# Moving the GCN degree normalisation (deg^-1/2) from the end of the last layer's projection phase into the middle of it, on ScalarE and VectorE

A Trainium2 kernel in raw Bass, reviewed for correctness before it was run.

## The reference

~~~python
import numpy as np
import jax
import jax.numpy as jnp
def _softmax(x, axis=-1):
    return jax.nn.softmax(x, axis=axis)
def _gelu(x):
    return jax.nn.gelu(x, approximate=True)
def _silu(x):
    return jax.nn.silu(x)
def _sigmoid(x):
    return jax.nn.sigmoid(x)
def _layernorm(x, axis=-1, eps=1e-05):
    m = jnp.mean(x, axis=axis, keepdims=True)
    v = jnp.var(x, axis=axis, keepdims=True)
    return (x - m) / jnp.sqrt(v + eps)
def _scatter_add(tgt, idx, src, axis=0):
    return tgt.at[idx].add(src)
def _segment_sum(src, seg, n):
    return jax.ops.segment_sum(src, seg, n)
kernel_name = 'mk_gnn_preln_d2_gnn_r8_460af6'
def setup_inputs(seed: int=0):
    np.random.seed(seed)
    _w = jnp.asarray
    def _rec_inputs():
        import jax
        import jax.numpy as jnp
        _gk = jax.random.key(seed)
        x = -0.0002949 + 1 * jax.random.normal(jax.random.fold_in(_gk, 1), (1250, 512), jnp.float32)
        _s = jax.random.randint(jax.random.fold_in(_gk, 2), (10000,), 0, 1250, jnp.int32)
        _d = jax.random.randint(jax.random.fold_in(_gk, 3), (10000,), 0, 1250, jnp.int32)
        _loop = jnp.arange(1250, dtype=jnp.int32)
        src = jnp.concatenate([_s, _d, _loop])
        dst = jnp.concatenate([_d, _s, _loop])
        _o = jnp.argsort(dst, stable=True)
        src = src[_o]
        dst = dst[_o]
        node_vec1 = jax.random.uniform(jax.random.fold_in(_gk, 12), (1250, 1), jnp.float32, 0.0, 0.999957)
        return (x, src, dst, node_vec1)
    x, src, dst, node_vec1 = _rec_inputs()
    def _L0_gnn_setup():
        import jax, jax.numpy as jnp
        import numpy as np
        N_NODES = 40962
        LATENT_DIM = 512
        N_EDGES = 81924
        NUM_BLOCKS = 4
        NUM_HEADS = 4
        NUM_FREQ = 32
        BASE_PERIOD = 16
        NOISE_EMB_DIM = 16
        EPS = 1e-05
        def _cond_layer_norm(x, cond, sw, sb, bw, bb):
            mu = jnp.mean(x, axis=-1, keepdims=True)
            var = jnp.var(x, axis=-1, keepdims=True)
            xn = (x - mu) * jax.lax.rsqrt(var + EPS)
            scale = cond @ sw + sb
            bias = cond @ bw + bb
            return xn * (1.0 + scale) + bias
        def _sparse_attention(x, src, dst, wq, bq, wk, bk, wv, bv, wo, bo):
            N, D = x.shape
            H, Dh = (NUM_HEADS, D // NUM_HEADS)
            q = (x @ wq + bq).reshape(N, H, Dh) * Dh ** (-0.5)
            k = (x @ wk + bk).reshape(N, H, Dh)
            v = (x @ wv + bv).reshape(N, H, Dh)
            scores = jnp.einsum('ehd,ehd->eh', q[src], k[dst])
            smax = jax.ops.segment_max(scores, src, num_segments=N)
            ex = jnp.exp(scores - smax[src])
            denom = jax.ops.segment_sum(ex, src, num_segments=N)
            attn = ex / denom[src]
            out = jax.ops.segment_sum(attn[:, :, None] * v[dst], src, num_segments=N)
            return out.reshape(N, D) @ wo + bo
        def _forward(x, edge_index, noise_levels, f_w1, f_b1, f_w2, f_b2, s1_w, s1_b, b1_w, b1_b, wq, bq, wk, bk, wv, bv, wo, bo, s2_w, s2_b, b2_w, b2_b, m_w1, m_b1, m_w2, m_b2):
            src, dst = (edge_index[0], edge_index[1])
            freqs = jnp.arange(1, NUM_FREQ + 1, dtype=x.dtype) * (2.0 * np.pi / BASE_PERIOD)
            ph = noise_levels * freqs
            emb = jnp.concatenate([jnp.sin(ph), jnp.cos(ph)], axis=-1)
            cond = jax.nn.silu(emb @ f_w1 + f_b1) @ f_w2 + f_b2
            for i in range(NUM_BLOCKS):
                y = _cond_layer_norm(x, cond, s1_w[i], s1_b[i], b1_w[i], b1_b[i])
                y = _sparse_attention(y, src, dst, wq[i], bq[i], wk[i], bk[i], wv[i], bv[i], wo[i], bo[i])
                x = x + y
                y = _cond_layer_norm(x, cond, s2_w[i], s2_b[i], b2_w[i], b2_b[i])
                y = jax.nn.relu(y @ m_w1[i] + m_b1[i]) @ m_w2[i] + m_b2[i]
                x = x + y
            return x
        key = jax.random.key(seed)
        ks = jax.random.split(key, 20)
        def w(k, shape, s=0.02):
            return jax.random.normal(k, shape, dtype=jnp.float32) * s
        D, B, C = (LATENT_DIM, NUM_BLOCKS, NOISE_EMB_DIM)
        z = lambda *s: jnp.zeros(s, jnp.float32)
        return {'latent_mesh_nodes': jax.random.normal(ks[0], (N_NODES, D), dtype=jnp.float32), 'edge_index': jax.random.randint(ks[1], (2, N_EDGES), 0, N_NODES, dtype=jnp.int32), 'noise_levels': jax.random.uniform(ks[2], (N_NODES, 1), dtype=jnp.float32), 'f_w1': w(ks[3], (2 * NUM_FREQ, C)), 'f_b1': z(C), 'f_w2': w(ks[4], (C, C)), 'f_b2': z(C), 's1_w': w(ks[5], (B, C, D)), 's1_b': z(B, D), 'b1_w': w(ks[6], (B, C, D)), 'b1_b': z(B, D), 'wq': w(ks[7], (B, D, D)), 'bq': z(B, D), 'wk': w(ks[8], (B, D, D)), 'bk': z(B, D), 'wv': w(ks[9], (B, D, D)), 'bv': z(B, D), 'wo': w(ks[10], (B, D, D)), 'bo': z(B, D), 's2_w': w(ks[11], (B, C, D)), 's2_b': z(B, D), 'b2_w': w(ks[12], (B, C, D)), 'b2_b': z(B, D), 'm_w1': w(ks[13], (B, D, D)), 'm_b1': z(B, D), 'm_w2': w(ks[14], (B, D, D)), 'm_b2': z(B, D)}
    _L0_gnn_all = _L0_gnn_setup()
    _L0_gnn_in = {k: v for k, v in _L0_gnn_all.items() if k in ('f_w1', 'f_b1', 'f_w2', 'f_b2', 's1_w', 's1_b', 'b1_w', 'b1_b', 'wq', 'bq', 'wk', 'bk', 'wv', 'bv', 'wo', 'bo', 's2_w', 's2_b', 'b2_w', 'b2_b', 'm_w1', 'm_b1', 'm_w2', 'm_b2')}
    del _L0_gnn_all
    def _L1_gnn_setup():
        import jax, jax.numpy as jnp
        import numpy as np
        N, E, D = (6250, 18750, 512)
        def _gcn_conv(x, src, dst, W, b, n):
            h = x @ W
            deg = jax.ops.segment_sum(jnp.ones_like(dst, dtype=x.dtype), dst, num_segments=n)
            dis = jnp.where(deg > 0, jax.lax.rsqrt(jnp.maximum(deg, 1.0)), 0.0)
            norm = dis[src] * dis[dst]
            msg = h[src] * norm[:, None]
            out = jax.ops.segment_sum(msg, dst, num_segments=n)
            return out + b
        key = jax.random.key(seed)
        k = jax.random.split(key, 6)
        x = jax.random.normal(k[0], (N, D), dtype=jnp.float32)
        edge_index = jax.random.randint(k[1], (2, E), 0, N, dtype=jnp.int64)
        s = 1.0 / np.sqrt(D)
        W1 = jax.random.uniform(k[2], (D, D), dtype=jnp.float32, minval=-s, maxval=s)
        b1 = jnp.zeros((D,), dtype=jnp.float32)
        W2 = jax.random.uniform(k[3], (D, D), dtype=jnp.float32, minval=-s, maxval=s)
        b2 = jnp.zeros((D,), dtype=jnp.float32)
        return {'x': x, 'edge_index': edge_index, 'W1': W1, 'b1': b1, 'W2': W2, 'b2': b2}
    _L1_gnn_all = _L1_gnn_setup()
    _L1_gnn_in = {k: v for k, v in _L1_gnn_all.items() if k in ('W1', 'b1', 'W2', 'b2')}
    del _L1_gnn_all
    return {'x': x, 'src': src, 'dst': dst, 'node_vec1': node_vec1, 'L0_gnn_f_w1': _L0_gnn_in['f_w1'], 'L0_gnn_f_b1': _L0_gnn_in['f_b1'], 'L0_gnn_f_w2': _L0_gnn_in['f_w2'], 'L0_gnn_f_b2': _L0_gnn_in['f_b2'], 'L0_gnn_s1_w': _L0_gnn_in['s1_w'], 'L0_gnn_s1_b': _L0_gnn_in['s1_b'], 'L0_gnn_b1_w': _L0_gnn_in['b1_w'], 'L0_gnn_b1_b': _L0_gnn_in['b1_b'], 'L0_gnn_wq': _L0_gnn_in['wq'], 'L0_gnn_bq': _L0_gnn_in['bq'], 'L0_gnn_wk': _L0_gnn_in['wk'], 'L0_gnn_bk': _L0_gnn_in['bk'], 'L0_gnn_wv': _L0_gnn_in['wv'], 'L0_gnn_bv': _L0_gnn_in['bv'], 'L0_gnn_wo': _L0_gnn_in['wo'], 'L0_gnn_bo': _L0_gnn_in['bo'], 'L0_gnn_s2_w': _L0_gnn_in['s2_w'], 'L0_gnn_s2_b': _L0_gnn_in['s2_b'], 'L0_gnn_b2_w': _L0_gnn_in['b2_w'], 'L0_gnn_b2_b': _L0_gnn_in['b2_b'], 'L0_gnn_m_w1': _L0_gnn_in['m_w1'], 'L0_gnn_m_b1': _L0_gnn_in['m_b1'], 'L0_gnn_m_w2': _L0_gnn_in['m_w2'], 'L0_gnn_m_b2': _L0_gnn_in['m_b2'], 'L1_gnn_W1': _L1_gnn_in['W1'], 'L1_gnn_b1': _L1_gnn_in['b1'], 'L1_gnn_W2': _L1_gnn_in['W2'], 'L1_gnn_b2': _L1_gnn_in['b2']}
def reference(x, src, dst, node_vec1, L0_gnn_f_w1, L0_gnn_f_b1, L0_gnn_f_w2, L0_gnn_f_b2, L0_gnn_s1_w, L0_gnn_s1_b, L0_gnn_b1_w, L0_gnn_b1_b, L0_gnn_wq, L0_gnn_bq, L0_gnn_wk, L0_gnn_bk, L0_gnn_wv, L0_gnn_bv, L0_gnn_wo, L0_gnn_bo, L0_gnn_s2_w, L0_gnn_s2_b, L0_gnn_b2_w, L0_gnn_b2_b, L0_gnn_m_w1, L0_gnn_m_b1, L0_gnn_m_w2, L0_gnn_m_b2, L1_gnn_W1, L1_gnn_b1, L1_gnn_W2, L1_gnn_b2):
    import jax
    import jax.numpy as jnp
    def _L0_gnn_ref(latent_mesh_nodes, edge_index, noise_levels, f_w1, f_b1, f_w2, f_b2, s1_w, s1_b, b1_w, b1_b, wq, bq, wk, bk, wv, bv, wo, bo, s2_w, s2_b, b2_w, b2_b, m_w1, m_b1, m_w2, m_b2):
        import jax, jax.numpy as jnp
        import numpy as np
        N_NODES = 40962
        LATENT_DIM = 512
        N_EDGES = 81924
        NUM_BLOCKS = 4
        NUM_HEADS = 4
        NUM_FREQ = 32
        BASE_PERIOD = 16
        NOISE_EMB_DIM = 16
        EPS = 1e-05
        def _cond_layer_norm(x, cond, sw, sb, bw, bb):
            mu = jnp.mean(x, axis=-1, keepdims=True)
            var = jnp.var(x, axis=-1, keepdims=True)
            xn = (x - mu) * jax.lax.rsqrt(var + EPS)
            scale = cond @ sw + sb
            bias = cond @ bw + bb
            return xn * (1.0 + scale) + bias
        def _sparse_attention(x, src, dst, wq, bq, wk, bk, wv, bv, wo, bo):
            N, D = x.shape
            H, Dh = (NUM_HEADS, D // NUM_HEADS)
            q = (x @ wq + bq).reshape(N, H, Dh) * Dh ** (-0.5)
            k = (x @ wk + bk).reshape(N, H, Dh)
            v = (x @ wv + bv).reshape(N, H, Dh)
            scores = jnp.einsum('ehd,ehd->eh', q[src], k[dst])
            smax = jax.ops.segment_max(scores, src, num_segments=N)
            ex = jnp.exp(scores - smax[src])
            denom = jax.ops.segment_sum(ex, src, num_segments=N)
            attn = ex / denom[src]
            out = jax.ops.segment_sum(attn[:, :, None] * v[dst], src, num_segments=N)
            return out.reshape(N, D) @ wo + bo
        def _forward(x, edge_index, noise_levels, f_w1, f_b1, f_w2, f_b2, s1_w, s1_b, b1_w, b1_b, wq, bq, wk, bk, wv, bv, wo, bo, s2_w, s2_b, b2_w, b2_b, m_w1, m_b1, m_w2, m_b2):
            src, dst = (edge_index[0], edge_index[1])
            freqs = jnp.arange(1, NUM_FREQ + 1, dtype=x.dtype) * (2.0 * np.pi / BASE_PERIOD)
            ph = noise_levels * freqs
            emb = jnp.concatenate([jnp.sin(ph), jnp.cos(ph)], axis=-1)
            cond = jax.nn.silu(emb @ f_w1 + f_b1) @ f_w2 + f_b2
            for i in range(NUM_BLOCKS):
                y = _cond_layer_norm(x, cond, s1_w[i], s1_b[i], b1_w[i], b1_b[i])
                y = _sparse_attention(y, src, dst, wq[i], bq[i], wk[i], bk[i], wv[i], bv[i], wo[i], bo[i])
                x = x + y
                y = _cond_layer_norm(x, cond, s2_w[i], s2_b[i], b2_w[i], b2_b[i])
                y = jax.nn.relu(y @ m_w1[i] + m_b1[i]) @ m_w2[i] + m_b2[i]
                x = x + y
            return x
        return _forward(latent_mesh_nodes, edge_index, noise_levels, f_w1, f_b1, f_w2, f_b2, s1_w, s1_b, b1_w, b1_b, wq, bq, wk, bk, wv, bv, wo, bo, s2_w, s2_b, b2_w, b2_b, m_w1, m_b1, m_w2, m_b2)
    def _L1_gnn_ref(x, edge_index, W1, b1, W2, b2):
        import jax, jax.numpy as jnp
        import numpy as np
        N, E, D = (6250, 18750, 512)
        def _gcn_conv(x, src, dst, W, b, n):
            h = x @ W
            deg = jax.ops.segment_sum(jnp.ones_like(dst, dtype=x.dtype), dst, num_segments=n)
            dis = jnp.where(deg > 0, jax.lax.rsqrt(jnp.maximum(deg, 1.0)), 0.0)
            norm = dis[src] * dis[dst]
            msg = h[src] * norm[:, None]
            out = jax.ops.segment_sum(msg, dst, num_segments=n)
            return out + b
        n = x.shape[0]
        loops = jnp.arange(n, dtype=edge_index.dtype)
        src = jnp.concatenate([edge_index[0], loops])
        dst = jnp.concatenate([edge_index[1], loops])
        h = _gcn_conv(x, src, dst, W1, b1, n)
        h = jax.nn.relu(h)
        return _gcn_conv(h, src, dst, W2, b2, n)
    edge_index = jnp.stack([src, dst])
    h = jnp.maximum(_layernorm(x, axis=-1), 0.0)
    x = x + _L0_gnn_ref(h, edge_index, node_vec1, L0_gnn_f_w1, L0_gnn_f_b1, L0_gnn_f_w2, L0_gnn_f_b2, L0_gnn_s1_w, L0_gnn_s1_b, L0_gnn_b1_w, L0_gnn_b1_b, L0_gnn_wq, L0_gnn_bq, L0_gnn_wk, L0_gnn_bk, L0_gnn_wv, L0_gnn_bv, L0_gnn_wo, L0_gnn_bo, L0_gnn_s2_w, L0_gnn_s2_b, L0_gnn_b2_w, L0_gnn_b2_b, L0_gnn_m_w1, L0_gnn_m_b1, L0_gnn_m_w2, L0_gnn_m_b2)
    h = jnp.maximum(_layernorm(x, axis=-1), 0.0)
    x = x + _L1_gnn_ref(h, edge_index, L1_gnn_W1, L1_gnn_b1, L1_gnn_W2, L1_gnn_b2)
    return x
_drawn_inputs = setup_inputs
def setup_inputs(seed=0):
    import zlib
    import numpy as np
    out = dict(_drawn_inputs(seed))
    spreads = {'L0_gnn_f_b1': (0.0, 0.8),
     'L0_gnn_f_b2': (0.0, 0.8),
     'L0_gnn_s1_b': (0.0, 0.744),
     'L0_gnn_b1_b': (0.0, 0.289),
     'L0_gnn_bq': (0.0, 0.8),
     'L0_gnn_bk': (0.0, 0.8),
     'L0_gnn_bv': (0.0, 0.1),
     'L0_gnn_bo': (0.0, 0.1),
     'L0_gnn_s2_b': (0.0, 0.45),
     'L0_gnn_b2_b': (0.0, 0.432),
     'L0_gnn_m_b1': (0.0, 0.1),
     'L0_gnn_m_b2': (0.0, 0.1),
     'L1_gnn_b1': (0.0, 0.341),
     'L1_gnn_b2': (0.0, 0.1)}
    factors = {'node_vec1': 8.0,
     'L0_gnn_f_w1': 8.0,
     'L0_gnn_f_w2': 8.0,
     'L0_gnn_s1_w': 8.0,
     'L0_gnn_b1_w': 8.0,
     'L0_gnn_wq': 4.653,
     'L0_gnn_wk': 4.522,
     'L0_gnn_s2_w': 8.0,
     'L0_gnn_b2_w': 8.0}
    for name, (base, spread) in spreads.items():
        noise = np.random.default_rng([zlib.crc32(name.encode()), seed]).standard_normal(out[name].shape)
        drawn = base * np.exp(spread * noise) if base else spread * noise
        out[name] = jnp.asarray(drawn.astype(out[name].dtype))
    for name, factor in factors.items():
        out[name] = (out[name] * factor).astype(out[name].dtype)
    return out
~~~

## The kernel before

This version passed the check below.

Parts that the change does not touch are left out, as marked.

~~~python
from contextlib import ExitStack
import concourse.bass as bass
from concourse import mybir
ALU = mybir.AluOpType
ACT = mybir.ActivationFunctionType
F32 = mybir.dt.float32
F32R = mybir.dt.float32r
F16 = mybir.dt.float16
BF16 = mybir.dt.bfloat16
I32 = mybir.dt.int32
AX_X = mybir.AxisListType.X
N = 1250
D = 512
E = 21250
L = 4
H = 4
DH = D // H
C = 16
NFREQ = 32
T = 125
NT = N // T
W = 2 * T
NC = NT // 2
KD = D // 128
EC = E // T
TRIO = 3
ECP = EC + TRIO
KC = 96
UNITS = 2 * H
PROJECTED = [1, 2, 3, 4, 0]
EPS = 1e-5
SCALE = DH ** -0.5
LN_AT = 1e-19
BIG = 1e38
FLOOR = 1e30
MAGIC = 1.5 * 2.0 ** 23
COLS = [(0, 512), (512, 1024), (1024, N)]
PIECES = [(0, 4), (4, 8), (8, NT)]
AHEAD = 2
AHEAD_OF = "sb y yT yTp zC v_e ct ct_t ct_e ttr Te zB k_e Tp q_st qg wa vt".split()
LOW_ROWS = 112
def build(nc, x, src, dst, node_vec1, f_w1, f_b1, f_w2, f_b2, s1_w, s1_b, b1_w, b1_b, wq, bq, wk, bk, wv, bv,
          wo, bo, s2_w, s2_b, b2_w, b2_b, m_w1, m_b1, m_w2, m_b2, g_W1, g_b1, g_W2, g_b2, out):
    counts_dram = nc.dram_tensor("counts_scratch", [N, N], F32, kind="Internal").ap()
    q_dram = nc.dram_tensor("q_scratch", [NC, 128, KD * W], F32, kind="Internal").ap()
    bias_dram = nc.dram_tensor("edge_bias_scratch", [N, N], F32, kind="Internal").ap()
    with ExitStack() as ctx:
# ... lines 48 to 60 left out
        def sem(name):
            return ctx.enter_context(nc.semaphore(name))
# ... lines 63 to 65 left out
        V = place("V", [T, 2, NT, D], F32R, r_kv + 2 * 4 * KD * N)
        pbuf = sb("pbuf", [T, 2 * N])
        P = pbuf[:, :].rearrange("p (b n) -> p b n", b=2)
# ... lines 69 to 71 left out
        PT = place("PT", [T, 2, 2, NT, W], F32R, r_pt)
        wa = place("wa", [128, 3, 2, KD, D], F32R, r_pt)
        WV, WK, WQ = (wa[:, i] for i in range(3))
# ... lines 75 to 78 left out
        WO = wm[:, 0]
        WOS = place("WOS", [128, 2, KD, D], F32R, r_wm)
# ... lines 81 to 192 left out
        ps = ctx.enter_context(nc.psum_tensor("ps", [128, 8, 512], F32))
        psf = ps[:, :, :].rearrange("p b n -> p (b n)")
        ACC = (0, 1536)
# ... lines 196 to 200 left out
        CONSTS = 16
        EARLY_CONSTS = 8
# ... lines 203 to 218 left out
        def _(sp):
# ... lines 220 to 291 left out
            def layer(l, last, first=False):
# ... lines 293 to 318 left out
                with sp.Fori(0, NC - 1) as g:
                    G = l * NC + g
# ... lines 321 to 364 left out
        def _(pool):
# ... lines 366 to 437 left out
            def q_head(l, g_, h):
                G = l * NC + g_
                if isinstance(g_, int) and g_ == 0:
                    pool.wait_ge(s["q_e"], KD * NC * l + KD * (NC - 1) + h + 1)
                else:
# ... lines 443 to 493 left out
            def layer(l, last):
# ... lines 495 to 501 left out
                with pool.Fori(0, NC - 1) as g_:
                    G = l * NC + g_
# ... lines 504 to 512 left out
                for c in range(NC):
                    h_low(l, c, (0, 1))
                    if c + 2 < NC:
                        cond_chunk(2 * NC * l + NC + c + 2, c + 2)
                    elif c + 2 == NC and not last:
                        split_ln(2 * l + 2)
                        cond_chunk(2 * NC * (l + 1), PROJECTED[0])
                    h_low(l, c, (2, 3))
                    if c + 1 < NC:
                        mlp_bias(l, c + 1)
                    if last and c > 0:
                        add_x(c - 1)
                    if c == 1:
                        pool.wait_ge(s["wmS"], 2 * l + 2)
                    if 0 < c < 4 and not (last and c > 1):
                        split_wa(wa_raw, l + 1, c - 1, 0 if last else 3 - c, 32 if last else 64, KD)
            for i in range(2):
# ... lines 530 to 536 left out
        def _(act):
# ... lines 538 to 555 left out
                    act.wait_ge(s[f"cnt_out{t % 2}"], 32 * (t // 2))
                for p, (a, b) in enumerate(PIECES):
                    act.wait_ge(s["ct_t"], AHEAD + (t * 3 + p + 1))
                    sc.activation(cblk[t % 2][:, a:b, :], ps_q[0:T, p % 2, 0:(b - a) * T].rearrange("p (t n) -> p t n", n=T),
                                  ACT.Copy).then_inc(s["ct_e"], 1)
            def bias_halves(i):
                act.wait_ge(s[f"c_ld{i % 2}"], 32 * (i // 2 + 1))
                if i >= 2:
                    act.wait_ge(s[f"bst_out{i % 2}"], 32 * (i // 2))
                sc.activation(b_rows[i % 2][:, :], c_rows[i % 2][:, :], ACT.Ln, bias=ln_at[:, :]).then_inc(s["bln"], 1)
                act.wait_ge(s["bln"], i + 1)
                sc.activation(c_rows[i % 2][:, :], c_rows[i % 2][:, :], ACT.Relu, bias=big[:, :], scale=-BIG).then_inc(s["bmask"], 1)
            def split_wa_hi():
                act.wait_ge(s["ldA"], 64)
                for i in (2, 1, 0):
                    sc.activation(wa[:, i, 0], wm[:, i], ACT.Copy).then_inc(s["wa_hi"], 1)
            def node_relu():
                act.wait_ge(s["i_st"], 2)
                sc.activation(dis_a[:, :], mv_all[:, :, 1], ACT.Ln, bias=eps[:, :]).then_inc(s["i_st"], 1)
                act.wait_ge(s["i_st"], 3)
                sc.activation(dis0[:, :], dis_a[:, :], ACT.Exp, scale=-0.5).then_inc(s["i_st"], 1)
                act.wait_ge(s["i_st"], 9)
                for t in range(NT):
                    sc.activation(z[:, t, :], z[:, t, :], ACT.Relu, bias=dis_b[:, t:t + 1], scale=dis[:, t:t + 1]).then_inc(s["z0"], 1)
            count_out(0)
            node_relu()
            split_wa_hi()
            for t in range(1, NT):
                count_out(t)
                blocks_out(t - 1)
            def rsqrt0(f):
                act.wait_ge(s["stats"], f + 1)
                sc.activation(lnv[:, :], mv[:, :, 1], ACT.Ln, bias=eps[:, :]).then_inc(s["lnv"], 1)
                act.wait_ge(s["lnv"], f + 1)
                sc.activation(r0[:, :], lnv[:, :], ACT.Exp, scale=-0.5).then_inc(s["r0"], 1)
            def front_relu(c):
                f = 2 * NC * L + c
                act.wait_ge(s["g_nb"], c + 1)
                act.wait_ge(s["yTp"], AHEAD + 2 * f - 2)
                for u in range(2):
                    e = sc.activation((xn if c % 2 else y)[:, u, :], z[:, 2 * c + u, :], ACT.Relu, bias=nt_a[:, u:u + 1], scale=rstd[:, u:u + 1])
                e.then_inc(s["y"], 1)
            def yT_out(f, yT=yT):
                for a in range(2):
                    act.wait_ge(s["yTp"], AHEAD + 2 * f + a + 1)
                    sc.activation(yT[:, 0, 2 * a:2 * a + 2].rearrange("p k n -> p (k n)"), ps_yT[:, a, 0:2 * W],
                                  ACT.Copy).then_inc(s["yThi"], 1)
            def q_out(l, n):
                act.wait_ge(s["q_st"], AHEAD + 16 * (l * (NC - 1) + n))
                act.wait_ge(s["qg"], AHEAD + H * NC * l)
                for j in range(KD):
                    if j % 2 == 0:
                        act.wait_ge(s["q_mm"], KD * (l * NC + n) + j + 2)
                        settled(act)
                    sc.activation(qc[:, j, :], ps_q[:, j // 2, (j % 2) * W:(j % 2 + 1) * W], ACT.Identity,
                                  bias=cols[:, bass.ds(l * KD + j, 1)], scale=SCALE).then_inc(s["q_e"], 1)
            def k_out(l, n):
                c = PROJECTED[n]
                for j in range(KD):
                    if j % 2 == 0:
                        act.wait_ge(s["k_mm"], KD * (l * NC + n) + j + 2)
                        settled(act)
                    sc.activation(kT[:, 0, j, c * W:(c + 1) * W], ps_yT[:, j // 2, (j % 2) * W:(j % 2 + 1) * W], ACT.Identity,
                                  bias=cols[:, bass.ds(l * KD + (L * KD + j), 1)]).then_inc(s["khi"], 1)
            def h_out(l, c):
                for j in range(KD):
                    act.wait_ge(s["h_mm"], KD * (l * NC + c) + (j | 1) + 1)
                    for o, name in ((hT[:, 0, j, :], "hhi"), (qc[:, j, :], "hraw")):
                        sc.activation(o, ps_q[:, j // 2, (j % 2) * W:(j % 2 + 1) * W], ACT.Relu,
                                      bias=cols[:, bass.ds(2 * L * KD + l * KD + j, 1)]).then_inc(s[name], 1)
            def split_m(l):
                act.wait_ge(s["ldM"], 16 * (l + 1))
                act.wait_ge(s["PV"], H * NC * (l + 1))
                sc.activation(wmS[:, 0, 0], wm[:, 2], ACT.Copy).then_inc(s["wm_hi"], 1)
                act.wait_ge(s["ldM2"], 16 * (l + 1))
                sc.activation(wmS[:, 1, 0], m2r[:, :, :], ACT.Copy).then_inc(s["wm_hi"], 1)
            def exp_unit(U, u):
                act.wait_ge(s["ttr"], AHEAD + U + 1)
                if u is not None:
                    sc.activation(P[:, u, :], P[:, u, :], ACT.Exp, bias=nmx[:, u:u + 1], scale=-1.0,
                                  accum_out=den[:, u:u + 1]).then_inc(s["exp"], 1)
            def turn_out(U, h, u):
                for i, (a, b) in enumerate(PIECES):
                    act.wait_ge(s["Tp"], AHEAD + 3 * U + i + 1)
                    sc.activation(PT[:, h % 2, 0, a:b, u * T:(u + 1) * T],
                                  ps_T[0:T, i, 0:(b - a) * T].rearrange("p (t n) -> p t n", n=T), ACT.Copy).then_inc(s["Thi"], 1)
            def attn_out(G, h):
                act.wait_ge(s["PV"], H * G + h + 1)
                sc.activation(outTg[:, h, :], ps_q[:, h % 2, 0:W], ACT.Copy).then_inc(s["oTh"], 1)
            def unit(G, k, last):
                turn_out(UNITS * G + k, k // 2, k % 2)
                if k + 2 < UNITS or not last:
                    exp_unit(UNITS * G + k + 2, k % 2)
            def attn_first(G, before):
                unit(G, 0, False)
                if before:
                    attn_out(G - 1, H - 1)
                unit(G, 1, False)
            def attn_rest(G, last, norm=None):
                for k in range(2, UNITS):
                    unit(G, k, last)
                    if k % 2:
                        attn_out(G, k // 2 - 1)
                    if last and k == UNITS - 1:
                        rsqrt0(norm)
            def degrees():
                act.wait_ge(s["g_dg"], 1)
                sc.activation(dis_a[:, :], dis_b[:, :], ACT.Ln).then_inc(s["g_dg"], 1)
                act.wait_ge(s["g_dg"], 2)
                sc.activation(dis0[:, :], dis_a[:, :], ACT.Exp, scale=-0.5).then_inc(s["g_dg"], 1)
            def layer(l, last, first=False):
                f = 2 * NC * l
                act.wait_ge(s["zm"], 2 * NC * l)
                for n in range(NC - 1):
                    yT_out(f + n, yT if n % 2 else yTb)
                    rsqrt0(f + n + 1)
                    q_out(l, n)
                    k_out(l, n)
                    if first:
                        for i in (2 * n, 2 * n + 1):
                            bias_halves(i)
                yT_out(f + NC - 1, yTb)
                q_out(l, NC - 1)
                k_out(l, NC - 1)
                if first:
                    for i in (NT - 2, NT - 1):
                        bias_halves(i)
                if last:
                    degrees()
                exp_unit(UNITS * NC * l, 0)
                exp_unit(UNITS * NC * l + 1, 1)
                attn_first(l * NC, False)
                with act.Fori(0, NC - 1) as g_:
                    attn_rest(l * NC + g_, False)
                    attn_first(l * NC + g_ + 1, True)
                f2 = 2 * NC * l + NC
                attn_rest(l * NC + NC - 1, True, f2)
                attn_out(l * NC + NC - 1, H - 1)
                split_m(l)
                if last:
                    for c in range(NC):
                        yT_out(f2 + c)
                        rsqrt0(f2 + c + 1)
                        if c == NC - 1:
                            front_relu(0)
                        h_out(l, c)
                    rsqrt0(f2 + NC + 1)
                    front_relu(1)
                else:
                    with act.Fori(0, NC) as c:
                        yT_out(f2 + c)
                        rsqrt0(f2 + c + 1)
                        h_out(l, c)
            rsqrt0(0)
            blocks_out(NT - 1)
            layer(0, False, True)
            with act.Fori(1, L - 1) as l:
                layer(l, False)
            layer(L - 1, True)
            fg = 2 * NC * L
            yT_out(fg)
            for c in range(NC):
                if c + 1 < NC:
                    yT_out(fg + c + 1, yT2 if c % 2 == 0 else yT)
                if c + 2 < NC:
                    rsqrt0(fg + c + 2)
                    front_relu(c + 2)
                for u in range(2):
                    act.wait_ge(s["g_hs_mm"], 2 * c + u + 1)
                    sc.activation(hs[:, 2 * c + u, :], ps_q[0:T, u, :], ACT.Copy, scale=dis[:, 2 * c + u:2 * c + u + 1]).then_inc(s["g_hs"], 1)
            for j in range(KD):
                for p, (a, b) in enumerate(COLS):
                    act.wait_ge(s["g_agd"], 3 * j + p + 1)
                    sc.activation(aggT[:, j, a:b], aggT[:, j, a:b], ACT.Relu,
                                  bias=cols[:, 3 * L * KD + j:3 * L * KD + j + 1]).then_inc(s["g_agT"], 1)
        @block.vector
        def _(dve):
            v = nc.vector
            dve.wait_ge(s["edge_ld"], 16 * 4)
            for i, r in ((0, 128), (1, EC - 128), (2, 128), (3, EC - 128)):
                e = v.tensor_copy(edge_f[0:r, i, :], edge_i[0:r, i, :])
            e.then_inc(s["edge_f"], 1)
            dve.wait_ge(s["consts"], EARLY_CONSTS)
            v.tensor_copy(low[:, :], low_i[:, :]).then_inc(s["prefix"], 1)
            v.tensor_scalar(freq[:, :], freq_i[:, :], 1.0 / 16, None, ALU.mult).then_inc(s["prefix"], 1)
            v.tensor_copy(iota16[:, :], iota_i[:, :]).then_inc(s["prefix"], 1)
            dve.wait_ge(s["prefix"], 2)
            dve.wait_ge(s["edge_f"], 1)
            for hf, r in ((0, 128), (1, EC - 128)):
                v.tensor_reduce(mm_[0:r, hf, 0:1], edge_f[0:r, 2 + hf, :], AX_X, ALU.max)
                v.tensor_reduce(mm_[0:r, hf, 1:2], edge_f[0:r, 2 + hf, :], AX_X, ALU.min)
                v.tensor_scalar(mm_[0:r, hf, 4:5], low[0:r, NT:NT + 1], -1.0, float(ECP - 128 * hf), ALU.mult, ALU.add)
                e = v.tensor_scalar(mm_[0:r, hf, 5:6], low[0:r, NT:NT + 1], float(1 + 128 * hf), None, ALU.add)
            e.then_inc(s["rm"], 1)
            dve.wait_ge(s["rm"], 1)
            for hf, r in ((0, 128), (1, EC - 128)):
                v.tensor_scalar(mm_[0:r, hf, 2:3], mm_[0:r, hf, 1:2], float(-T), None, ALU.add)
                e = v.tensor_scalar(rel[0:r, hf, NT:2 * NT], low[0:r, 0:NT], mm_[0:r, hf, 0:1], None, ALU.is_le)
            e.then_inc(s["rel"], 1)
            dve.wait_ge(s["rel"], 1)
            for hf, r in ((0, 128), (1, EC - 128)):
                e = v.scalar_tensor_tensor(out=rel[0:r, hf, 0:NT], in0=low[0:r, 0:NT], scalar=mm_[0:r, hf, 2:3],
                                           in1=rel[0:r, hf, NT:2 * NT], op0=ALU.is_gt, op1=ALU.mult)
            e.then_inc(s["rel"], 1)
            dve.wait_ge(s["rel"], 2)
            for hf, r in ((0, 128), (1, EC - 128)):
                v.tensor_scalar(cand[0:r, hf, 0:NT], rel[0:r, hf, 0:NT], mm_[0:r, hf, 4:5], None, ALU.mult)
                e = v.tensor_scalar(cand[0:r, hf, NT:2 * NT], rel[0:r, hf, 0:NT], mm_[0:r, hf, 5:6], None, ALU.mult)
            e.then_inc(s["cand"], 1)
            dve.wait_ge(s["edge_t"], 1)
            v.tensor_copy(edgeT[:, :, 0:EC], ps[0:T, 7, 0:2 * EC].rearrange("p (a e) -> p a e", a=2)).then_inc(s["edgeT"], 1)
            dve.wait_ge(s["cand_t"], 1)
            v.tensor_reduce(red[:, :], ps[0:2 * NT, 5, 0:EC], AX_X, ALU.max).then_inc(s["red"], 1)
            dve.wait_ge(s["red_t"], 1)
            n_tab = [0]
            def tab_step(ins):
                n_tab[0] += 1
                ins.then_inc(s["tab"], 1)
                dve.wait_ge(s["tab"], n_tab[0])
            R = [rtab[:, i * NT:(i + 1) * NT] for i in range(6)]
            tab_step(v.tensor_copy(rtab[:, 0:2 * NT], ps[0:1, 5, 256:256 + 2 * NT]))
            tab_step(v.tensor_tensor(R[3], R[0], R[1], ALU.add))
            tab_step(v.tensor_scalar(R[4], R[3], float(-ECP), 1.0, ALU.add, ALU.max))
            tab_step(v.tensor_scalar(R[2], R[0], -1.0, float(ECP), ALU.mult, ALU.add))
            tab_step(v.tensor_scalar(tab[:, 0:NT], R[2], float(ECP - TRIO), None, ALU.min))
            tab_step(v.tensor_scalar(R[1], R[4], 1.0 / TRIO, 1.0 / TRIO, ALU.mult, ALU.add))
            tab_step(v.tensor_scalar(R[5], R[1], MAGIC, -MAGIC, ALU.add, ALU.add))
            tab_step(v.tensor_copy(tab[:, NT:2 * NT], R[5]))
            tab_step(v.memset(rtab[:, 0:2], 0.0))
            for t in range(2, NT, 2):
                tab_step(v.tensor_tensor(rtab[:, t:t + 2], rtab[:, t - 2:t], R[5][:, t - 2:t], ALU.add))
            v.tensor_copy(tab[:, 2 * NT:3 * NT], R[0]).then_inc(s["tabi"], 1)
            dve.wait_ge(s["tabi"], 1)
            dve.wait_ge(s["edgeT"], 1)
            dve.wait_ge(s["prefix"], 3)
            def one_hots(t):
                ring = t % 2
                first = dve.value_load(tab[0:1, t:t + 1], min_val=0, max_val=ECP - TRIO)
                trios = dve.value_load(tab[0:1, NT + t:NT + t + 1], min_val=1, max_val=EC // TRIO + 1)
                before = dve.value_load(tab[0:1, 2 * NT + t:2 * NT + t + 1], min_val=0, max_val=(EC // TRIO + 1) * NT)
                with dve.Fori(0, trios) as i:
                    used = dve.snap((before + i) * TRIO)
                    chunk0 = dve.snap((first + i * TRIO).with_bounds(min_val=0, max_val=ECP - TRIO))
                    for b in range(TRIO):
# ... lines 800 to 902 left out
                e.then_inc(s["y"], 1)
            def yT_low(f, yT=yT):
                for a in range(2):
                    dve.wait_ge(s["yThi"], 2 * f + a + 1)
                    v.tensor_tensor(yT[:, 1, 2 * a:2 * a + 2].rearrange("p k n -> p (k n)"), ps_yT[:, a, 0:2 * W],
                                    yT[:, 0, 2 * a:2 * a + 2].bitcast(F32).rearrange("p k n -> p (k n)"),
                                    ALU.subtract).then_inc(s["yT"], 1)
            def split_m(l, i):
                dve.wait_ge(s["wm_hi"], 2 * l + i + 1)
                v.tensor_tensor(wmS[:, i, 1], m2r[:, :, :] if i else wm[:, 2], wmS[:, i, 0].bitcast(F32), ALU.subtract).then_inc(s["wmS"], 1)
            def k_out(l, n):
                c = PROJECTED[n]
                for j in range(KD):
                    if j % 2 == 0:
                        dve.wait_ge(s["khi"], KD * (l * NC + n) + j + 2)
                        settled(dve)
                    v.scalar_tensor_tensor(out=kT[:, 1, j, c * W:(c + 1) * W], in0=ps_yT[:, j // 2, (j % 2) * W:(j % 2 + 1) * W],
                                           scalar=cols[:, bass.ds(l * KD + (L * KD + j), 1)],
                                           in1=kT[:, 0, j, c * W:(c + 1) * W].bitcast(F32), op0=ALU.add,
                                           op1=ALU.subtract).then_inc(s["k_e"], 1)
            def v_out(l, n, u):
                dve.wait_ge(s["ldA"], 64 * (l + 1))
                dve.wait_ge(s["v_mm"], 2 * (l * NC + n) + u + 1)
                dve.wait_ge(s["v_e"], AHEAD + 2 * (l * NC + n) - 1 + u)
                v.tensor_tensor(ztmp[:, u, :], ps_q[0:T, u, :], bvb[:, :], ALU.add).then_inc(s["vt"], 1)
            def score_max(G, U, u, first):
                dve.wait_ge(s["S"], U + 1)
                dve.wait_ge(s[f"st{u}"], 32 * (G + 1))
                if not first:
                    dve.wait_ge(s["Tp"], AHEAD + (3 * (U - 1)))
                settled(dve)
                v.tensor_tensor_reduce(out=P[:, u, :], in0=ps_S, in1=bt[:, u, :], scale=-1.0, scalar=FLOOR,
                                       op0=ALU.add, op1=ALU.min, accum_out=nmx[:, u:u + 1]).then_inc(s["ttr"], 1)
            def normalise(U, u):
                dve.wait_ge(s["exp"], U + 1)
                v.tensor_scalar(dmx[:, u:u + 1], den[:, u:u + 1], 1e-30, None, ALU.max).then_inc(s["dmx"], 1)
                dve.wait_ge(s["dmx"], U + 1)
                v.reciprocal(rden[:, u:u + 1], dmx[:, u:u + 1]).then_inc(s["rden"], 1)
                dve.wait_ge(s["rden"], U + 1)
                v.tensor_scalar(P[:, u, :], P[:, u, :], rden[:, u:u + 1], None, ALU.mult).then_inc(s["P"], 1)
            def turn_low(U, h, u):
                for i, (a, b) in enumerate(PIECES):
                    dve.wait_ge(s["Thi"], 3 * U + i + 1)
                    o = PT[:, h % 2, :, a:b, u * T:(u + 1) * T]
                    v.tensor_tensor(o[:, 1], ps_T[0:T, i, 0:(b - a) * T].rearrange("p (t n) -> p t n", n=T),
                                    o[:, 0].bitcast(F32), ALU.subtract).then_inc(s["Te"], 1)
            def out_low(G, h):
                dve.wait_ge(s["oTh"], H * G + h + 1)
                v.tensor_tensor(outTl[:, h, :], ps_q[:, h % 2, 0:W], outTg[:, h, :].bitcast(F32), ALU.subtract).then_inc(s["oT"], 1)
            def attn_add(l, g_):
                G = l * NC + g_
                for u in range(2):
                    dve.wait_ge(s["zb"], 2 * G + u + 1)
                    dve.wait_ge(s["wo_mm"], 2 * G + u + 1)
                    v.tensor_tensor(tile_of(g_, u), ps_q[0:T, u, :], tile_of(g_, u), ALU.add).then_inc(s["zB"], 1)
            def mlp_add(l, c, yT=yT):
                a = l * NC + c
                for u in range(2):
                    dve.wait_ge(s["zm"], 2 * a + u + 1)
                    dve.wait_ge(s["o_mm"], 2 * a + u + 1)
                    v.tensor_tensor(tile_of(c, u), ps_q[0:T, u, :], tile_of(c, u), ALU.add).then_inc(s["zC"], 1)
                    if u == 0:
                        yT_low(2 * NC * l + NC + c + 1, yT)
            def unit(G, k, last):
                n = k + 2
                if n < UNITS or not last:
                    score_max(G + n // UNITS, UNITS * G + n, n % 2, False)
                turn_low(UNITS * G + k, k // 2, k % 2)
                if n < UNITS or not last:
                    normalise(UNITS * G + n, n % 2)
            def attn_first(l, g_, before):
                for k in range(2):
                    unit(l * NC + g_, k, False)
                    if before and k == 0:
                        out_low(l * NC + g_ - 1, H - 1)
                if before:
                    attn_add(l, g_ - 1)
            def attn_rest(l, g_, last):
                for k in range(2, UNITS):
                    unit(l * NC + g_, k, last)
                    if k % 2:
                        out_low(l * NC + g_, k // 2 - 1)
            def front_relu(c):
                f = 2 * NC * L + c
                dve.wait_ge(s["zx"], 2 * (c + 1))
                front_stats(f, c)
                front_rstd(f)
                v.scalar_tensor_tensor(out=nt_a[:, :], in0=mv[:, :, 0], scalar=-1.0, in1=rstd[:, :], op0=ALU.mult,
                                       op1=ALU.mult).then_inc(s["g_nb"], 1)
            def degrees():
                v.tensor_scalar(dis_b[:, :], deg[:, :], 1.0, None, ALU.add).then_inc(s["g_dg"], 1)
                dve.wait_ge(s["g_dg"], 3)
                v.tensor_tensor(dis_a[:, :], dis_b[:, :], dis0[:, :], ALU.mult).then_inc(s["g_dg"], 1)
                dve.wait_ge(s["g_dg"], 4)
                v.tensor_tensor(dis_a[:, :], dis_a[:, :], dis0[:, :], ALU.mult).then_inc(s["g_dg"], 1)
                dve.wait_ge(s["g_dg"], 5)
                v.tensor_scalar(dis_b[:, :], dis_a[:, :], -0.5, 1.5, ALU.mult, ALU.add).then_inc(s["g_dg"], 1)
                dve.wait_ge(s["g_dg"], 6)
                v.tensor_tensor(dis[:, :], dis_b[:, :], dis0[:, :], ALU.mult).then_inc(s["g_dg"], 1)
                dve.wait_ge(s["g_dg"], 7)
            def project(l, n):
                f, c = 2 * NC * l + n + 1, PROJECTED[n + 1]
                front_stats(f, c)
                front_norm(f, c)
                front_mod(f)
                k_out(l, n)
                v_out(l, n, 0)
                yT_low(f, yTb if n % 2 else yT)
                v_out(l, n, 1)
            def layer(l, last, first=False):
                f = 2 * NC * l
                dve.wait_ge(s["zC"], AHEAD + f)
                settled(dve)
                for n in range(NC - 1):
                    project(l, n)
                    if first:
                        for i in (2 * n, 2 * n + 1):
                            edge_bias(i)
                k_out(l, NC - 1)
                if last:
                    degrees()
                U = UNITS * NC * l
                v_out(l, NC - 1, 0)
                score_max(l * NC, U, 0, True)
                v_out(l, NC - 1, 1)
                if first:
                    edge_bias(NT - 2)
                normalise(U, 0)
                score_max(l * NC, U + 1, 1, True)
                if first:
                    edge_bias(NT - 1)
                normalise(U + 1, 1)
                attn_first(l, 0, False)
                with dve.Fori(0, NC - 1) as g_:
                    attn_rest(l, g_, False)
                    attn_first(l, g_ + 1, True)
                attn_rest(l, NC - 1, True)
                f2 = 2 * NC * l + NC
                dve.wait_ge(s["zB"], AHEAD + f + 2 * (NC - 1))
                dve.wait_ge(s["Tp"], AHEAD + 3 * UNITS * NC * (l + 1))
                front_stats(f2, 0)
                front_norm(f2, 0)
                out_low(l * NC + NC - 1, H - 1)
                front_mod(f2)
                split_m(l, 0)
                attn_add(l, NC - 1)
                yT_low(f2)
                split_m(l, 1)
                dve.wait_ge(s["zB"], AHEAD + f + 2 * NC)
                settled(dve)
                with dve.Fori(0, NC - 1) as c:
                    front_stats(f2 + c + 1, c + 1)
                    front_norm(f2 + c + 1, c + 1)
                    front_mod(f2 + c + 1)
                    mlp_add(l, c)
                dve.wait_ge(s["zC"], AHEAD + f + 2 * (NC - 1))
                if last:
                    front_relu(0)
                    front_relu(1)
                else:
                    front_stats(f2 + NC, PROJECTED[0])
                    front_norm(f2 + NC, PROJECTED[0])
                    front_mod(f2 + NC)
                mlp_add(l, NC - 1, yT if last else yTb)
            dve.wait_ge(s["z0"], NT)
            front_stats(0, PROJECTED[0])
            front_norm(0, PROJECTED[0])
            front_mod(0)
            yT_low(0, yTb)
            layer(0, False, True)
            with dve.Fori(1, L - 1) as l:
                layer(l, False)
            layer(L - 1, True)
            fg = 2 * NC * L
            dve.wait_ge(s["zC"], AHEAD + fg)
            for c in range(1, NC):
                if c + 1 < NC:
                    front_relu(c + 1)
                yT_low(fg + c, yT2 if c % 2 else yT)
                if c == 1:
                    for t in range(NT):
                        e = v.tensor_scalar(diags[:, t * T:(t + 1) * T], ident[0:T, 0:T], dis[:, t:t + 1], None, ALU.mult)
                    e.then_inc(s["g_diag"], 1)
            dve.wait_ge(s["g_cnt"], 32 * 6)
            dve.wait_ge(s["g_cnt2"], 32 * 4)
            for t in range(NT):
                e = v.tensor_tensor(counts[t][:, t * T:(t + 1) * T], counts[t][:, t * T:(t + 1) * T], ident[0:T, 0:T], ALU.add)
            e.then_inc(s["g_A"], 1)
            dve.wait_ge(s["wa"], AHEAD + 3 * L + 1)
            dve.wait_ge(s["g_bc"], 1)
            v.tensor_copy(disb[:, :], psf[:, 1536:1536 + N]).then_inc(s["g_disb"], 1)
            dve.wait_ge(s["g_disb"], 1)
            for j in range(KD):
                o = 1536 * (j % 2)
                for p, (a, b) in enumerate(COLS):
                    dve.wait_ge(s["g_ag"], 3 * j + p + 1)
                    v.tensor_tensor(aggT[:, j, a:b], psf[:, o + a:o + b], disb[:, a:b], ALU.mult).then_inc(s["g_agd"], 1)
            for t in range(NT):
                dve.wait_ge(s["g_hs_mm"], NT + t + 1)
                v.tensor_scalar(hs[:, t, :], ps_q[0:T, t % 2, :], dis[:, t:t + 1], None, ALU.mult).then_inc(s["g_hs"], 1)
            for t in range(NT):
                dve.wait_ge(s["g_ft"], t + 1)
                v.scalar_tensor_tensor(out=ztmp[:, t % 2, :], in0=ps[0:T, t % 2, :], scalar=dis[:, t:t + 1], in1=bvb[:, :],
                                       op0=ALU.mult, op1=ALU.add).then_inc(s["g_fin"], 1)
                dve.wait_ge(s["g_fin"], t + 1)
                v.tensor_tensor(z[:, t, :], z[:, t, :], ztmp[:, t % 2, :], ALU.add).then_inc(s["g_fz"], 1)
        @block.tensor
        def _(pe):
            mm = nc.tensor.matmul
            turn = nc.tensor.transpose
            pe.wait_ge(s["ident"], 2)
            pe.wait_ge(s["edge_f"], 1)
            off = 0
            for i, r in ((0, 128), (1, EC - 128), (2, 128), (3, EC - 128)):
                e = turn(ps[0:T, 7, off:off + r], edge_f[0:r, i, :], ident[0:r, 0:r])
                off += r
            e.then_inc(s["edge_t"], 1)
            pe.wait_ge(s["brow_ld"], 16 * 4)
            nb_ = 3 * L * KD + KD
            turn(ps[:, 6, 0:nb_], brow[:, :], ident[0:nb_, 0:nb_]).then_inc(s["brow_t"], 1)
            pe.wait_ge(s["cand"], 1)
            turn(ps[0:2 * NT, 5, 0:128], cand[:, 0, :], ident[:, :])
            turn(ps[0:2 * NT, 5, 128:EC], cand[0:EC - 128, 1, :], ident[0:EC - 128, 0:EC - 128]).then_inc(s["cand_t"], 1)
            pe.wait_ge(s["red"], 1)
            turn(ps[0:1, 5, 256:256 + 2 * NT], red[:, 0:1], ident[0:2 * NT, 0:2 * NT]).then_inc(s["red_t"], 1)
            def trips(t):
                return (pe.value_load(tab[0:1, NT + t:NT + t + 1], min_val=1, max_val=EC // TRIO + 1),
                        pe.value_load(tab[0:1, 2 * NT + t:2 * NT + t + 1], min_val=0, max_val=(EC // TRIO + 1) * NT))
            def open_counts(t):
                if t >= 2:
                    pe.wait_ge(s["ct"], AHEAD + t - 1)
                for a, b in COLS:
                    mm(psf[0:T, ACC[t % 2] + a:ACC[t % 2] + b], zeros16[:, 0:T], zeros16[:, 0:b - a], start=True, stop=False,
                       skip_group_check=True)
            def count_tile(t, trios, before):
                ring, o = t % 2, ACC[t % 2]
# ... lines 1139 to 1184 left out
            def product(out_, lhs, rhs, start, stop):
                for i, (a, b) in enumerate(((0, 0), (0, 1), (1, 0))):
                    e = mm(out_, lhs(a), rhs(b), start=start and i == 0, stop=stop and i == 2)
                return e
            def scale_bias(f, i):
# ... lines 1190 to 1207 left out
            def features(out_banks, w, rhs, name, f=None, free=None):
                for j in range(KD):
                    if free is not None and j % 2 == 0:
                        pe.wait_ge(s[free[0]], AHEAD + free[1] - 1 + j // 2)
                    for k in range(KD):
                        if f is not None and j == 0 and k % 2 == 0:
                            pe.wait_ge(s["yT"], AHEAD + 2 * f + k // 2 + 1)
                        e = product(out_banks[:, j // 2, (j % 2) * W:(j % 2 + 1) * W], lambda i: w[:, i, k, j * 128:(j + 1) * 128],
# ... lines 1216 to 1385 left out
_P = "L0_gnn_"
_INS = ["x", "src", "dst", "node_vec1"] + [_P + n for n in (
    "f_w1 f_b1 f_w2 f_b2 s1_w s1_b b1_w b1_b wq bq wk bk wv bv wo bo s2_w s2_b b2_w b2_b m_w1 m_b1 m_w2 m_b2").split()] + [
    "L1_gnn_W1", "L1_gnn_b1", "L1_gnn_W2", "L1_gnn_b2"]
def kernel(**inputs):
# ... lines 1391 to 1396 left out
    for name in _INS:
        a = _np.ascontiguousarray(inputs[name])
        arrays[f"in_{name}_dram"] = a
        args.append(nc.dram_tensor(f"in_{name}_dram", a.shape, _mybir.dt.from_np(a.dtype), kind="ExternalInput").ap())
    args.append(nc.dram_tensor("out_0_dram", (N, D), F32, kind="ExternalOutput").ap())
# ... lines 1402 to 1405 left out
~~~

## The change

The GCN stage after the four attention layers needs `dis`, the inverse square root of each node's degree plus one. It is built by a short ping-pong between VectorE and ScalarE: a Ln, an Exp and one Newton step. The change takes this `degrees()` exchange off the path between the last K projection and the first attention scores. It places the exchange inside the projection loop of the last layer, after `project(l, 1)` on VectorE and after the matching `yT_out` at `n == 2` on ScalarE, where both engines already meet.

~~~diff
--- before.py
+++ after.py
@@ -667,8 +667,10 @@
                 f = 2 * NC * l
                 act.wait_ge(s["zm"], 2 * NC * l)
                 for n in range(NC - 1):
                     yT_out(f + n, yT if n % 2 else yTb)
+                    if last and n == 2:
+                        degrees()
                     rsqrt0(f + n + 1)
                     q_out(l, n)
                     k_out(l, n)
                     if first:
@@ -679,10 +681,8 @@
                 k_out(l, NC - 1)
                 if first:
                     for i in (NT - 2, NT - 1):
                         bias_halves(i)
-                if last:
-                    degrees()
                 exp_unit(UNITS * NC * l, 0)
                 exp_unit(UNITS * NC * l + 1, 1)
                 attn_first(l * NC, False)
                 with act.Fori(0, NC - 1) as g_:
@@ -1014,14 +1014,14 @@
                 dve.wait_ge(s["zC"], AHEAD + f)
                 settled(dve)
                 for n in range(NC - 1):
                     project(l, n)
+                    if last and n == 1:
+                        degrees()
                     if first:
                         for i in (2 * n, 2 * n + 1):
                             edge_bias(i)
                 k_out(l, NC - 1)
-                if last:
-                    degrees()
                 U = UNITS * NC * l
                 v_out(l, NC - 1, 0)
                 score_max(l * NC, U, 0, True)
                 v_out(l, NC - 1, 1)
~~~

## The check

The check is the build for the chip, then a run in the instruction-level simulator with its race detector on. The run must end, and the outputs must be finite and agree with the reference within bounds. The ways it can end:

A. it passes
B. a data race: two accesses to the same memory (SBUF, PSUM or DRAM) that nothing orders, a PSUM bank conflict among them
C. a semaphore race: a wait that different increments can meet, or an increment or clear that is not ordered with a wait and can change what the wait sees
D. deadlock or hang: instructions wait on each other for ever, whether the build finds the cycle, the simulator stops, or the run times out
E. NaN or inf turns up in an output or on the way
F. wrong values: finite, but they differ from the reference by more than the check allows
G. a read of memory that was never written or still holds another tile's data, or an access out of bounds
H. the build refuses the kernel: no space, an operand or instruction that the hardware rules do not allow, or a check of the builder such as low-precision accumulation
I. the chip stops the program with an error

## The review, before the run

The change moves one call on each of two engines. No operand, shape or increment changes. The risks are a cycle between the two in-order engines, a buffer of the exchange that is live at the new place, and an ordering that the old place supplied by accident.

**Deadlock, the first risk.** NC is 5, so both loops run n = 0..3, and `n == 2` and `n == 1` each occur once. With l = 3, f = 30.
- ScalarE at n = 2 runs `yT_out(32)`, then blocks on `act.wait_ge(s["g_dg"], 1)`. VectorE supplies that increment after the whole of `project(3, 1)`.
- `project(3, 1)` handles front index 32. `front_norm(32)` needs `r0` from `rsqrt0(32)`, which ScalarE issues at n = 1.
- `k_out(3, 1)` on VectorE needs `khi` from ScalarE's `k_out(3, 1)`, also at n = 1.
- `v_out(3, 1, u)` needs `v_mm` from the PE. Those matmuls share `ps_q` with the q projection, whose `q_out(3, 1)` ScalarE also finishes at n = 1.
- `yT_low(32)` needs `yThi >= 65` and `66`. `yT_out(32)` posts these, and it stands before `degrees()` on ScalarE. With the call one line earlier, this would have been a cycle.

The old code gives a second proof. After `yT_out(32)`, ScalarE went to `rsqrt0(33)`, which waits for `stats >= 34`. VectorE raises that in `front_stats(33)`, the start of `project(3, 2)`. ScalarE was therefore already parked there until VectorE left `project(3, 1)`. Nothing VectorE, PE or Pool needs to finish that projection can depend on later ScalarE work.

Inside the exchange, VectorE raises `g_dg` to 1. ScalarE's Ln and Exp raise it to 2 and 3. VectorE then takes it through 4, 5, 6 and 7, each wait matching a unique predecessor. VectorE's wait for 3 needs only ScalarE's two activations, so it ends. ScalarE then runs `rsqrt0(33)` and VectorE runs `project(3, 2)`.

**Buffers.** The exchange touches `deg`, `dis_a`, `dis_b`, `dis0` and `dis`.
- The previous visible users of `dis_*` are in `node_relu`. VectorE passes `dve.wait_ge(s["z0"], NT)` before any layer, so rewriting `dis_b` and `dis` is ordered after ScalarE's reads.
- `front_relu` uses `nt_a` and `rstd`, not these buffers. The visible consumers of `dis` (`hs`, `diags`, the final scaling) run after the layers, so an earlier write stays ordered before them.
- No PSUM is touched, so no bank conflict can be added.

**Ordering that was removed.** In the old place, the `g_dg` waits stood between `k_out(l, NC - 1)` and `v_out` on VectorE, and before `exp_unit` on ScalarE. Layers 0 to 2 run those sequences without the exchange and passed, so score, exp and V evacuation do not rely on it.

**Semaphore counts.** Only program order moves. `stats`, `r0`, `yThi`, `khi`, `k_e`, `vt` and `q_e` keep their totals and the relative order of their increments. `g_dg` is still raised seven times by the exchange. `last` is a Python flag that is true only for the unrolled `layer(L - 1, True)`, so the exchange never enters a hardware loop.

**Numerics.** The arithmetic is identical: `deg + 1 >= 1`, Ln, Exp at -0.5, one Newton step. Activation functions are unchanged; at most table loads move.

**Least trusted place.** The producer of `deg`, and the placement of `deg` and `dis_*`, are in left-out lines. A late write of `deg`, or a small buffer laid over one used in projections 2 to 4, would break this. The row counts are written and read back during counting and layer 0, so `deg` is very probably finished three layers earlier. The `dis_*` tiles are [T, NT] fp32, about 40 bytes per partition, and give little reason for aliasing.

Chances: A 0.94, B 0.02, C 0.005, D 0.02, E 0.002, F 0.006, G 0.003, H 0.003, I 0.001.

Forecast: A

## The result

The version passed the check. It also gave the right result on a Trainium2 chip.

## An earlier try

An earlier version of this change deadlocked:

~~~text
DeadlockException: Deadlock detected!
simulate(): machine quiescent with 48 timeline(s) still parked — deadlock:
  core 0 I-10876: parked on DeviceAcquire { device: Engine { engine: PE, component: WAIT_STAGE }, role: OTHER, parts: DeviceParts { mask: 65535, mode: 0 } }
  core 0 I-10876: parked on SemWait { wait: SyncWait { sync_type: semaphore, id: 161, ant_name: Some("yT"), wait_mode: sem_ge_imm, wait_value: Some(67), wait_reg: None }, receive_overhead_ns: 29 }
  core 0 I-10877: parked on DeviceAcquire { device: Engine { engine: PE, component: WAIT_STAGE }, role: OTHER, parts: DeviceParts { mask: 65535, mode: 0 } }
  core 0 I-10878: parked on DeviceAcquire { device: Engine { engine: PE, component: WAIT_STAGE }, role: OTHER, parts: DeviceParts { mask: 65535, mode: 0 } }
  core 0 I-10879: parked on DeviceAcquire { device: Engine { engine: PE, component: WAIT_STAGE }, role: OTHER, parts: DeviceParts { mask: 65535, mode: 0 } }
  core 0 I-10880: parked on DeviceAcquire { device: Engine { engine: PE, component: WAIT_STAGE }, role: OTHER, parts: DeviceParts { mask: 65535, mode: 0 } }
[cut]
~~~

From that version to this one:

~~~diff
--- before.py
+++ after.py
@@ -662,23 +662,23 @@
                 act.wait_ge(s["g_dg"], 1)
                 sc.activation(dis_a[:, :], dis_b[:, :], ACT.Ln).then_inc(s["g_dg"], 1)
                 act.wait_ge(s["g_dg"], 2)
                 sc.activation(dis0[:, :], dis_a[:, :], ACT.Exp, scale=-0.5).then_inc(s["g_dg"], 1)
             def layer(l, last, first=False):
                 f = 2 * NC * l
                 act.wait_ge(s["zm"], 2 * NC * l)
                 for n in range(NC - 1):
                     yT_out(f + n, yT if n % 2 else yTb)
+                    if last and n == 2:
+                        degrees()
                     rsqrt0(f + n + 1)
                     q_out(l, n)
                     k_out(l, n)
-                    if last and n == 1:
-                        degrees()
                     if first:
                         for i in (2 * n, 2 * n + 1):
                             bias_halves(i)
                 yT_out(f + NC - 1, yTb)
                 q_out(l, NC - 1)
                 k_out(l, NC - 1)
                 if first:
                     for i in (NT - 2, NT - 1):
                         bias_halves(i)
~~~

## Which parts matter

Each of these was run through the same check:

- the change without its part at lines 671 to 671 (from `rsqrt0(f + n + 1)`) of the kernel before: deadlocked ("DeadlockException: Deadlock detected! / simulate(): machine quiescent with 13 timeline(s) still parked — deadlock: /   core 0 I-10979: parked on SemWait { wait: SyncWait { sync_type: semaphore, id: 173, ant_name: Some("q_e"), wait_mode: sem_ge_imm, wait_value: Some(72), wait_reg: None }, receive_overhead_ns: 12 }")
- the change without its part at lines 683 to 684 (from `if last:`) of the kernel before: failed with a data race ("RaceCondition: Single-core race (core 0) / READ(dis_a_96) without proper synchronization with prior op WRITE(dis_a_96) which is Activation instruction #1049, but this READ is only synchronized with Activation instructions through #1040. / Prior Instruction I-3219 : ACT Activation wait:S[g_dg]>=1 out=[dt.float32@dis_a_96_set:[[10, 125], [1, 10]]] in=[dt.float32@dis_b_97_set:[[10, 125], [1, 10]], 0, 1, 0] func=ActivationFunctionType.Ln  update:S[g_dg]++1")
- the change without its part at lines 1018 to 1018 (from `if first:`) of the kernel before: deadlocked ("DeadlockException: Deadlock detected! / simulate(): machine quiescent with 9 timeline(s) still parked — deadlock: /   core 0 I-10973: parked on SemWait { wait: SyncWait { sync_type: semaphore, id: 173, ant_name: Some("q_e"), wait_mode: sem_ge_imm, wait_value: Some(72), wait_reg: None }, receive_overhead_ns: 12 }")

## Why

**Where ScalarE blocks, the riskiest place.** NC is 5 and the last layer is l = 3, so `f = 2 * NC * l` is 30. At n = 2 ScalarE runs `yT_out(f + n, ...)`, which is `yT_out(32)`, and then `degrees()`, whose first line is `act.wait_ge(s["g_dg"], 1)`. VectorE raises that count after `project(l, 1)`, which handles front 32.

Inside that projection, `yT_low(f, yTb if n % 2 else yT)` waits for `yThi` at `2 * f + a + 1`, which is 65 and 66. `yT_out(32)` posts both. It stands before ScalarE's wait, so VectorE can finish the projection. When VectorE reaches its own `degrees()`, it has seen 66, so ScalarE has already issued all of `yT_out(32)` and has only the exchange ahead of it.

The kernel before supports this. After `yT_out(32)`, ScalarE next met `rsqrt0(33)`, which waits for `stats` at 34. VectorE gets to front 33 only in `project(l, 2)`. ScalarE therefore already had to stand still at this point until VectorE left `project(l, 1)`.

**The slip that breaks it.** The earlier try put ScalarE's `degrees()` at the end of trip n = 1, after `k_out(l, n)` and so before `yT_out(32)`. In code order, ScalarE had `degrees()` and then `yT_out(32)`. VectorE had `yT_low(32)` and then `degrees()`. ScalarE waits for a `g_dg` increment behind `yT_low(32)`, and VectorE waits for a `yThi` increment behind ScalarE's wait.

The tool text agrees. The PE is parked on `yT` at 67, and `features` waits at `AHEAD + 2 * f + k // 2 + 1`, which is 67 for f = 32 and the first half. That is the first half that `yT_low(32)` never delivered. The PE is a victim of the cycle, not part of it.

**Both halves of the exchange must be present.** The exchange alternates: VectorE raises `g_dg` to 1, ScalarE to 2 and 3, VectorE to 4 through 7.
- Without ScalarE's new call, VectorE stays at `dve.wait_ge(s["g_dg"], 3)` and never reaches front 33. ScalarE then stays in `rsqrt0(33)`.
- Without VectorE's new call, ScalarE stays at `g_dg >= 1`.

In both, `q_out(3, 2)` never runs. Four increments per projection give 60 + 12 = 72 for `q_e` after it, and both runs deadlocked with a waiter on exactly 72.

**The old calls must go, because the waits are absolute.** With ScalarE's old call kept, its second pass meets `g_dg` already past 1 and 2. The second Exp's `act.wait_ge(s["g_dg"], 2)` is met by old increments and no longer waits for the second Ln. The detector reported a read of `dis_a` not ordered after the Ln that wrote it. The printed text does not name the reader; by code order it is the second Exp, on the same engine. Keeping VectorE's old call was not run.

**Buffers of the exchange.** In a single pass, VectorE overwrites `dis_a` only after `g_dg >= 3`, when Exp has read it. It replaces the `deg + 1` in `dis_b` only after `g_dg >= 5`, after Ln read it. The arithmetic is unchanged and `dis` is finished earlier than before.

**Not settled.** The producer of `deg` and the placement of the small tiles are in left-out lines. The passing run shows no race there, but no printed line proves it. No timing is shown, so any gain in speed is open.

## On a chip

The version gave the right result on a Trainium2 chip, so the chip run leaves no visible fault in values for that run; speed is not shown. The Trainium skill's page "VectorE: DVE Perf Modes" says the drain between two VectorE instructions does not make a read after a write on that engine safe, and the code meets this with a `g_dg` wait before every dependent step of `degrees()`.

## The review in hindsight

The review was right. The deciding step was to place `yThi` 65 and 66, needed by `yT_low(32)`, against ScalarE's order: `yT_out(32)` "stands before `degrees()` on ScalarE". It added that one line earlier "this would have been a cycle", and the earlier try, with the call just before that trip's `yT_out(32)`, deadlocked in that way.

Its second argument, that ScalarE already stood at `rsqrt0(33)` until VectorE left the projection, is also sound; the wait is printed, while the `stats` increment is in the left-out `front_stats`.

One thing was left thin. It counted seven `g_dg` increments but did not say that the waits compare with fixed values, so a second call would find them all met. The run with ScalarE's old call kept shows that as a race on `dis_a`. The change removes both old calls, so this did not affect the forecast.

## What to carry to other kernels

When a handshake between two in-order engines is moved, list on each engine what stands just before and just after the new place, and check that whatever one engine needs to reach its half is posted by the other before that other blocks. One line decided between a pass and a deadlock here. A helper that raises a semaphore and waits for its own new increments at fixed counts should not be called twice with the same counts unless the semaphore is cleared in between: a second call can find its waits already met and lose the ordering, even between two instructions of one engine. In a deadlock report, turn the parked count into a trip number and look for the engine that failed to post it, since the engine named may only be a victim.
